# A change to a kernel

A Trainium2 kernel in Tile for eight cores. Each change is traced through the code before it is run; then its result is given, and at the end why.

## The inputs

From the reference program:

~~~python
kernel_name = 'mk_xattn_ffn_d1_seqx_r8_7d802f'
~~~

The reference program's inputs, by name, type and shape, before any split over the cores:

~~~text
x: bfloat16 [8, 56, 128]
ctx_768: bfloat16 [8, 1500, 96]
L0_xattn_Wq: bfloat16 [128, 512]
L0_xattn_Wk: bfloat16 [96, 512]
L0_xattn_Wv: bfloat16 [96, 512]
L0_xattn_Wout: bfloat16 [512, 128]
L0_xattn_bout: bfloat16 [128]
L0_ffn_clip_x: bfloat16 [1]
L0_ffn_clip_down: bfloat16 [1]
L0_ffn_w_gate: bfloat16 [352, 128]
L0_ffn_w_up: bfloat16 [352, 128]
L0_ffn_w_down: bfloat16 [128, 352]
~~~

## The kernel

This version passes the check below.

~~~python
from concourse import bass, mybir
from concourse.libnrt import PhysicalAddress, get_dma_mask_from_physical, logical_to_physical_core_id
F32 = mybir.dt.float32
BF = mybir.dt.bfloat16
FH = mybir.dt.float16
ALU = mybir.AluOpType
ACT = mybir.ActivationFunctionType
AX = mybir.AxisListType
PSUM = bass.MemoryType.PSUM
N = 56
D = 128
CD = 96
H = 8
KP = 125
NJ = 12
Q = H * N
EPS = 1e-5
MAGIC = 12582912.0
CORES = 8
def input_shard_spec():
    batch = (("core_a", "core_b", "hbm"), None, None)
    return {"x": batch, "ctx_768": batch}
def kernel(tc, ins, outs):
    nc = tc.nc
    out = outs[0]
    pool_cm = tc.tile_pool(name="sb", bufs=1)
    work_cm = tc.tile_pool(name="work", bufs=2)
    ps_sim_cm = tc.tile_pool(name="ps_sim", bufs=2, space=PSUM)
    ps_tp_cm = tc.tile_pool(name="ps_tp", bufs=3, space=PSUM)
    ps_acc_cm = tc.tile_pool(name="ps_acc", bufs=1, space=PSUM)
    with pool_cm as sb, work_cm as wk, ps_sim_cm as ps_sim, ps_tp_cm as ps_tp, ps_acc_cm as ps_acc:
        kernel(nc, tc, ins, out, sb, wk, ps_sim, ps_tp, ps_acc)
def kernel(nc, tc, ins, out, sb, wk, ps_sim, ps_tp, ps_acc):
    def T(shape, dt, name):
        return sb.tile(shape, dt, name=name, tag=name)
    def PT(shape, dt, name):
        return ps_tp.tile(shape, dt, name=name, tag="tp")
    identf = T([128, 128], F32, "identf")
    nc.gpsimd.memset(identf[:], 1.0)
    nc.gpsimd.affine_select(out=identf[:], in_=identf[:], pattern=[[-1, 128]], compare_op=ALU.is_equal,
                            fill=0.0, base=0, channel_multiplier=1)
    ident = T([128, 128], BF, "ident")
    nc.vector.tensor_copy(ident[:], identf[:])
    identh = T([128, 128], FH, "identh")
    nc.vector.tensor_copy(identh[:], identf[:])
    ones1 = T([1, 128], F32, "ones1")
    nc.vector.memset(ones1[:], 1.0)
    epsc = T([N, 1], F32, "epsc")
    nc.vector.memset(epsc[:], EPS)
    oall = T([N, 7, D], BF, "oall")
    nc.gpsimd.memset(oall[:], 0.0)
    x_sb = T([N, D], BF, "x_sb")
    nc.sync.dma_start(out=x_sb[:], in_=ins["x"][0])
    wq = T([D, 512], BF, "wq")
    nc.sync.dma_start(out=wq[:], in_=ins["L0_xattn_Wq"][:, :])
    wkk = T([CD, 512], BF, "wkk")
    nc.sync.dma_start(out=wkk[:], in_=ins["L0_xattn_Wk"][:, :])
    ctx = T([KP, NJ, CD], BF, "ctx")
    nc.scalar.dma_start(out=ctx[:], in_=ins["ctx_768"][0].rearrange("(p j) d -> p j d", j=NJ))
    wv = T([CD, 512], BF, "wv")
    nc.sync.dma_start(out=wv[:], in_=ins["L0_xattn_Wv"][:, :])
    wo = T([128, 4, 2, D], BF, "wo")
    nc.vector.memset(wo[:], 0.0)
    wo_src = ins["L0_xattn_Wout"].rearrange("(c s p) d -> s p c d", s=2, p=64)
    nc.sync.dma_start(out=wo[0:64, :, 0, :], in_=wo_src[0])
    nc.sync.dma_start(out=wo[64:128, :, 1, :], in_=wo_src[1])
    w2 = T([128, 6, D], BF, "w2")
    for k, nm in enumerate(("L0_ffn_w_gate", "L0_ffn_w_up")):
        src = ins[nm]
        nc.sync.dma_start(out=w2[:, 3 * k:3 * k + 2, :], in_=src[0:256, :].rearrange("(c p) d -> p c d", p=128))
        nc.sync.dma_start(out=w2[:, 3 * k + 2, :], in_=src[224:352, :])
    wd = T([D, 352], BF, "wd")
    nc.sync.dma_start(out=wd[:], in_=ins["L0_ffn_w_down"][:, :])
    bb = T([N, D], BF, "bb")
    nc.gpsimd.dma_start(out=bb[:], in_=ins["L0_xattn_bout"][:].partition_broadcast(N))
    clips = T([128, 2], BF, "clips")
    nc.gpsimd.dma_start(out=clips[:, 0:1], in_=ins["L0_ffn_clip_x"][:].partition_broadcast(128))
    nc.gpsimd.dma_start(out=clips[:, 1:2], in_=ins["L0_ffn_clip_down"][:].partition_broadcast(128))
    M1 = T([1, CORES, 1], F32, "M1")
    M2 = T([1, CORES, 1], F32, "M2")
    def layernorm(src, dst, nm):
        st = T([N, 6], F32, nm + "st")
        nc.vector.bn_stats(out=st[:], in_=src)
        mv = T([N, 2], F32, nm + "mv")
        nc.vector.bn_aggr(out=mv[:], in_=st[:])
        lv = T([N, 1], F32, nm + "lv")
        nc.scalar.activation(out=lv[:], in_=mv[:, 1:2], func=ACT.Ln, bias=epsc[:])
        rs = T([N, 1], F32, nm + "rs")
        nc.scalar.activation(out=rs[:], in_=lv[:], func=ACT.Exp, scale=-0.5)
        nc.vector.tensor_scalar(out=dst, in0=src, scalar1=mv[:, 0:1], scalar2=rs[:], op0=ALU.subtract, op1=ALU.mult)
    with tc.collective(replica_groups=[list(range(CORES))], shared_outs=[M1[:], M2[:], oall[:]], sems=3) as cc:
        xn = T([N, D], FH, "xn")
        layernorm(x_sb[:], xn[:], "a")
        pxn = PT([D, N], FH, "pxn")
        nc.tensor.transpose(pxn[:], xn[:], identh[0:N, 0:N])
        xnT = T([D, N], FH, "xnT")
        nc.vector.tensor_copy(xnT[:], pxn[:])
        pwk = PT([128, 4, CD], BF, "pwk")
        for c in range(4):
            nc.tensor.transpose(pwk[:, c, :], wkk[:, 128 * c:128 * c + 128], ident[0:CD, 0:CD])
        wkT = T([128, 4, CD], BF, "wkT")
        nc.scalar.copy(wkT[:], pwk[:])
        pq = PT([128, 4, N], F32, "pq")
        for c in range(4):
            nc.tensor.matmul(pq[:, c, :], lhsT=wq[:, 128 * c:128 * c + 128], rhs=xnT[:], start=True, stop=True)
        qT = T([128, 4, 2, N], FH, "qT")
        nc.gpsimd.memset(qT[:], 0.0)
        nc.vector.tensor_copy(qT[0:64, :, 0, :], pq[0:64])
        nc.vector.tensor_copy(qT[64:128, :, 1, :], pq[64:128])
        pqk = PT([CD, 4, 2 * N], F32, "pqk")
        for c in range(4):
            nc.tensor.matmul(pqk[:, c, :], lhsT=wkT[:, c, :], rhs=qT[:, c].rearrange("p s n -> p (s n)"),
                             start=True, stop=True)
        qk = T([CD, Q], FH, "qk")
        nc.vector.tensor_copy(qk[:], pqk[:].rearrange("p c n -> p (c n)"))
        ctxT = T([CD, NJ, 128], BF, "ctxT")
        for g in range(2):
            pc = PT([CD, 6, 128], BF, "pc")
            for k in range(6):
                nc.tensor.transpose(pc[:, k, 0:KP], ctx[:, 6 * g + k, :], ident[0:KP, 0:KP])
            nc.vector.tensor_copy(ctxT[:, 6 * g:6 * g + 6, 0:KP], pc[:, :, 0:KP])
        ctx1 = T([KP, NJ, 98], BF, "ctx1")
        nc.gpsimd.memset(ctx1[:], 1.0)
        nc.gpsimd.tensor_copy(ctx1[:, :, 0:CD], ctx[:])
        acc = ps_acc.tile([2 * N, 4, 97], F32, name="acc", tag="acc")
        for g in range(6):
            sp = ps_sim.tile([KP, 2, 512], F32, name="sp", tag="sp")
            for k in range(2):
                nc.tensor.matmul(sp[:, k, 0:Q], lhsT=ctxT[:, 2 * g + k, 0:KP], rhs=qk[:], start=True, stop=True)
            pr = wk.tile([KP, 2, Q], FH, name="pr", tag="pr", bufs=3)
            nc.scalar.activation(out=pr[:], in_=sp[:, :, 0:Q], func=ACT.Exp, scale=0.125)
            for k in range(2):
                j = 2 * g + k
                for c in range(4):
                    nc.tensor.matmul(acc[:, c, :], lhsT=pr[:, k, 112 * c:112 * c + 112], rhs=ctx1[:, j, 0:97],
                                     start=(j == 0 and c == 0), stop=(j == NJ - 1), skip_group_check=True)
        pwv = PT([128, 4, CD], BF, "pwv")
        for c in range(4):
            nc.tensor.transpose(pwv[:, c, :], wv[:, 128 * c:128 * c + 128], ident[0:CD, 0:CD])
        wvT = T([128, 4, CD], BF, "wvT")
        nc.vector.tensor_copy(wvT[:], pwv[:])
        wvo = T([CD, 4, 2, D], FH, "wvo")
        for g in range(2):
            pw = PT([CD, 2, 256], F32, "pw")
            for k in range(2):
                c = 2 * g + k
                nc.tensor.matmul(pw[:, k, :], lhsT=wvT[:, c, :], rhs=wo[:, c].rearrange("p s d -> p (s d)"),
                                 start=True, stop=True)
            nc.vector.tensor_copy(wvo[:, 2 * g:2 * g + 2].rearrange("p c s d -> p c (s d)"), pw[:])
        amax = T([128, 6], F32, "amax")
        nc.vector.tensor_reduce(out=amax[:], in_=w2[:], axis=AX.X, op=ALU.max, apply_absolute_value=True)
        wsc = T([128, 6], F32, "wsc")
        nc.vector.tensor_scalar(out=wsc[:], in0=amax[:], scalar1=1.0 / 127.0, scalar2=None, op0=ALU.mult)
        winv = T([128, 6], F32, "winv")
        nc.vector.reciprocal(winv[:], wsc[:])
        wt = T([128, 6, D], F32, "wt")
        w2q = T([128, 6, D], BF, "w2q")
        for c in range(6):
            nc.vector.tensor_scalar(out=wt[:, c, :], in0=w2[:, c, :], scalar1=winv[:, c:c + 1], scalar2=MAGIC,
                                    op0=ALU.mult, op1=ALU.add)
        nc.vector.tensor_scalar(out=w2q[:], in0=wt[:], scalar1=MAGIC, scalar2=None, op0=ALU.subtract)
        w2T = T([D, 6, 128], BF, "w2T")
        pw2 = PT([D, 6, 128], BF, "pw2")
        for c in range(6):
            nc.tensor.transpose(pw2[:, c, :], w2q[:, c, :], ident[:])
        nc.vector.tensor_copy(w2T[:], pw2[:])
        dmax = T([D, 1], F32, "dmax")
        nc.vector.tensor_reduce(out=dmax[:], in_=wd[:], axis=AX.X, op=ALU.max, apply_absolute_value=True)
        dsc = T([D, 1], F32, "dsc")
        nc.vector.tensor_scalar(out=dsc[:], in0=dmax[:], scalar1=1.0 / 127.0, scalar2=None, op0=ALU.mult)
        dinv = T([D, 1], F32, "dinv")
        nc.vector.reciprocal(dinv[:], dsc[:])
        dt_ = T([D, 352], F32, "dt_")
        nc.vector.tensor_scalar(out=dt_[:], in0=wd[:], scalar1=dinv[:], scalar2=MAGIC, op0=ALU.mult, op1=ALU.add)
        wdq = T([D, 352], BF, "wdq")
        nc.vector.tensor_scalar(out=wdq[:], in0=dt_[:], scalar1=MAGIC, scalar2=dsc[:], op0=ALU.subtract, op1=ALU.mult)
        pwd = PT([128, 3, D], BF, "pwd")
        for c, lo in enumerate((0, 128, 224)):
            nc.tensor.transpose(pwd[:, c, :], wdq[:, lo:lo + 128], ident[:])
        wdT = T([128, 3, D], BF, "wdT")
        nc.vector.tensor_copy(wdT[:], pwd[:])
        nc.vector.memset(wdT[0:32, 2, :], 0.0)
        ce = T([128, 2], F32, "ce")
        nc.scalar.activation(out=ce[:], in_=clips[:], func=ACT.Exp, scale=-1.0)
        ce1 = T([128, 2], F32, "ce1")
        nc.vector.tensor_scalar(out=ce1[:], in0=ce[:], scalar1=1.0, scalar2=None, op0=ALU.add)
        sg = T([128, 2], F32, "sg")
        nc.vector.reciprocal(sg[:], ce1[:])
        sc127 = T([128, 2], F32, "sc127")
        nc.vector.tensor_scalar(out=sc127[:], in0=sg[:], scalar1=1.0 / 127.0, scalar2=None, op0=ALU.mult)
        k127 = T([128, 2], F32, "k127")
        nc.vector.tensor_scalar(out=k127[:], in0=ce1[:], scalar1=127.0, scalar2=None, op0=ALU.mult)
        wscx = T([128, 6], F32, "wscx")
        nc.vector.tensor_scalar(out=wscx[:], in0=wsc[:], scalar1=sc127[:, 0:1], scalar2=None, op0=ALU.mult)
        xb = T([N, D], F32, "xb")
        nc.vector.tensor_tensor(out=xb[:], in0=x_sb[:], in1=bb[:], op=ALU.add)
        rz = T([2 * N, 4], F32, "rz")
        nc.vector.reciprocal(rz[:], acc[:, :, 96])
        on = T([2 * N, 4, CD], FH, "on")
        nc.vector.tensor_tensor(out=on[:], in0=acc[:, :, 0:CD], in1=rz[:].unsqueeze(2).to_broadcast([2 * N, 4, CD]),
                                op=ALU.mult)
        pot = PT([CD, 4, 112], FH, "pot")
        for c in range(4):
            nc.tensor.transpose(pot[:, c, :], on[:, c, :], identh[0:112, 0:112])
        ot = T([CD, 4, 112], FH, "ot")
        nc.vector.tensor_copy(ot[:], pot[:])
        py = PT([N, D], F32, "py")
        for h in range(H):
            c, s = divmod(h, 2)
            nc.tensor.matmul(py[:], lhsT=ot[:, c, N * s:N * s + N], rhs=wvo[:, c, s, :], start=(h == 0), stop=(h == H - 1))
        x1 = T([N, D], F32, "x1")
        nc.vector.tensor_tensor(out=x1[:], in0=py[:], in1=xb[:], op=ALU.add)
        x2 = T([N, D], F32, "x2")
        layernorm(x1[:], x2[:], "b")
        def chipmax(src, mine_name, M, sem, kcol, P):
            rm = T([P, 1], F32, mine_name + "rm")
            nc.vector.tensor_reduce(out=rm[:], in_=src, axis=AX.XY if len(src.shape) == 3 else AX.X, op=ALU.max,
                                    apply_absolute_value=True)
            prm = PT([1, P], F32, mine_name + "prm")
            nc.tensor.transpose(prm[:], rm[:], identf[0:P, 0:P])
            mine = T([1, 1], F32, mine_name)
            nc.vector.tensor_reduce(out=mine[:], in_=prm[:], axis=AX.X, op=ALU.max)
            inc = cc.remote_dma_broadcast_einops(M[:], mine[:], remote_sem=cc.sems[sem], repeat="R p c -> S p R c")
            cc.wait_inc(cc.sems[sem], inc, acquire=[M[:]])
            pm = PT([128, CORES], F32, mine_name + "pm")
            nc.tensor.matmul(pm[:], lhsT=ones1[:], rhs=M[:].rearrange("p r c -> p (r c)"), start=True, stop=True)
            gm = T([128, 1], F32, mine_name + "gm")
            nc.vector.tensor_reduce(out=gm[:], in_=pm[:], axis=AX.X, op=ALU.max)
            rg = T([128, 1], F32, mine_name + "rg")
            nc.vector.reciprocal(rg[:], gm[:])
            return gm, rg
        def quant(dst, src, rg, kcol, shape, nm):
            t = T(shape, F32, nm + "t")
            nc.vector.tensor_scalar(out=t[:], in0=src, scalar1=rg[:], scalar2=kcol, op0=ALU.mult, op1=ALU.mult)
            t2 = T(shape, F32, nm + "t2")
            nc.vector.tensor_scalar(out=t2[:], in0=t[:], scalar1=127.0, scalar2=-128.0, op0=ALU.min, op1=ALU.max)
            nc.vector.tensor_scalar(out=dst, in0=t2[:], scalar1=MAGIC, scalar2=MAGIC, op0=ALU.add, op1=ALU.subtract)
        px2 = PT([D, N], F32, "px2")
        nc.tensor.transpose(px2[:], x2[:], identf[0:N, 0:N])
        gm1, rg1 = chipmax(x2[:], "m1", M1, 0, None, N)
        xq = T([D, N], BF, "xq")
        quant(xq[:], px2[:], rg1, k127[:, 0:1], [D, N], "qa")
        sgu = T([128, 6], F32, "sgu")
        nc.vector.tensor_scalar(out=sgu[:], in0=wscx[:], scalar1=gm1[:], scalar2=None, op0=ALU.mult)
        pg = PT([128, 3, N], F32, "pg")
        pu = PT([128, 3, N], F32, "pu")
        for c in range(3):
            nc.tensor.matmul(pg[:, c, :], lhsT=w2T[:, c, :], rhs=xq[:], start=True, stop=True)
        for c in range(3):
            nc.tensor.matmul(pu[:, c, :], lhsT=w2T[:, 3 + c, :], rhs=xq[:], start=True, stop=True)
        sl = T([128, 3, N], F32, "sl")
        hh = T([128, 3, N], F32, "hh")
        for c in range(3):
            nc.scalar.activation(out=sl[:, c, :], in_=pg[:, c, :], func=ACT.Silu, scale=sgu[:, c:c + 1])
        for c in range(3):
            nc.vector.scalar_tensor_tensor(out=hh[:, c, :], in0=pu[:, c, :], scalar=sgu[:, 3 + c:4 + c], in1=sl[:, c, :],
                                           op0=ALU.mult, op1=ALU.mult)
        gm2, rg2 = chipmax(hh[:], "m2", M2, 1, None, 128)
        hq = T([128, 3, N], BF, "hq")
        quant(hq[:], hh[:], rg2, k127[:, 1:2], [128, 3, N], "qb")
        sh = T([128, 1], F32, "sh")
        nc.vector.tensor_scalar(out=sh[:], in0=gm2[:], scalar1=sc127[:, 1:2], scalar2=None, op0=ALU.mult)
        po = PT([N, D], F32, "po")
        for c in range(3):
            nc.tensor.matmul(po[:], lhsT=hq[:, c, :], rhs=wdT[:, c, :], start=(c == 0), stop=(c == 2))
        fin = T([N, D], BF, "fin")
        nc.vector.scalar_tensor_tensor(out=fin[:], in0=po[:], scalar=sh[0:N, :], in1=x1[:], op0=ALU.mult, op1=ALU.add)
        nc.sync.dma_start(out=out[0], in_=fin[:])
        for arm in tc.SwitchCoreId([mybir.EngineType.Pool], n=512):
            rank = arm.logical % CORES
            base = arm.logical - rank
            def phys(r):
                return logical_to_physical_core_id((base + r) % 128, arm.node_id_4 & 1, trn_type="TRN2")
            root = phys(0)
            if rank == 0:
                total = sum(bin(get_dma_mask_from_physical(phys(r), root)).count("1") for r in range(1, CORES))
                cc.wait_inc(cc.sems[2], total, acquire=[oall[:]])
            else:
                cc.remote_dma(oall[:, rank - 1, :], fin[:], remote_sem=cc.sems[2],
                              pid=PhysicalAddress.from_phys(root).pnc, routing_id=arm.pa.rid,
                              dma_engine_mask=get_dma_mask_from_physical(arm.pa.phys, root))
    nc.sync.dma_start(out=out[1:8].rearrange("b n d -> n b d"), in_=oall[:])
~~~

## The check

Each version is built for the chip and then run in the instruction-level simulator with its race detector on. The run must end, and the outputs must be finite and agree with the reference within bounds. A version can fail by a data race, a semaphore race, a deadlock, NaN or inf, wrong values, a read of memory that it has not written, or a refusal by the build. The simulator fills memory that was never written with NaN and refuses most reads of bytes that still belong to an earlier tile. Tile gives a tile its slot at its first write; tiles of one tag take their slots in the order in which the code first writes them, while other ready work may be reordered; a deadlock over slots is found when the kernel is built.

## Change 1, to the kernel above

~~~diff
--- before.py
+++ after.py
@@ -3,9 +3,11 @@
 F32 = mybir.dt.float32
 BF = mybir.dt.bfloat16
 FH = mybir.dt.float16
+I32 = mybir.dt.int32
 ALU = mybir.AluOpType
 ACT = mybir.ActivationFunctionType
 AX = mybir.AxisListType
+ENG = mybir.EngineType
 PSUM = bass.MemoryType.PSUM
 N = 56
 D = 128
@@ -13,260 +15,386 @@
 H = 8
 KP = 125
 NJ = 12
-Q = H * N
 EPS = 1e-5
 MAGIC = 12582912.0
+SHIFT = 24.0
+ZLO = 1.0
+ZHI = 60000.0
 CORES = 8
 def input_shard_spec():
     batch = (("core_a", "core_b", "hbm"), None, None)
     return {"x": batch, "ctx_768": batch}
 def kernel(tc, ins, outs):
     nc = tc.nc
-    out = outs[0]
-    pool_cm = tc.tile_pool(name="sb", bufs=1)
-    work_cm = tc.tile_pool(name="work", bufs=2)
-    ps_sim_cm = tc.tile_pool(name="ps_sim", bufs=2, space=PSUM)
-    ps_tp_cm = tc.tile_pool(name="ps_tp", bufs=3, space=PSUM)
-    ps_acc_cm = tc.tile_pool(name="ps_acc", bufs=1, space=PSUM)
-    with pool_cm as sb, work_cm as wk, ps_sim_cm as ps_sim, ps_tp_cm as ps_tp, ps_acc_cm as ps_acc:
-        kernel(nc, tc, ins, out, sb, wk, ps_sim, ps_tp, ps_acc)
-def kernel(nc, tc, ins, out, sb, wk, ps_sim, ps_tp, ps_acc):
+    sb_cm = tc.tile_pool(name="sb", bufs=1)
+    wk_cm = tc.tile_pool(name="wk", bufs=2)
+    sim_cm = tc.tile_pool(name="ps_sim", bufs=2, space=PSUM)
+    acc_cm = tc.tile_pool(name="ps_acc", bufs=2, space=PSUM)
+    tp_cm = tc.tile_pool(name="ps_tp", bufs=2, space=PSUM)
+    with sb_cm as sb, wk_cm as wk, sim_cm as ps_sim, acc_cm as ps_acc, tp_cm as ps_tp:
+        kernel(nc, tc, ins, outs[0], sb, wk, ps_sim, ps_acc, ps_tp)
+def kernel(nc, tc, ins, out, sb, wk, ps_sim, ps_acc, ps_tp):
+    pe, act, dve, pool = nc.tensor, nc.scalar, nc.vector, nc.gpsimd
     def T(shape, dt, name):
         return sb.tile(shape, dt, name=name, tag=name)
     def PT(shape, dt, name):
         return ps_tp.tile(shape, dt, name=name, tag="tp")
-    identf = T([128, 128], F32, "identf")
-    nc.gpsimd.memset(identf[:], 1.0)
-    nc.gpsimd.affine_select(out=identf[:], in_=identf[:], pattern=[[-1, 128]], compare_op=ALU.is_equal,
-                            fill=0.0, base=0, channel_multiplier=1)
-    ident = T([128, 128], BF, "ident")
-    nc.vector.tensor_copy(ident[:], identf[:])
-    identh = T([128, 128], FH, "identh")
-    nc.vector.tensor_copy(identh[:], identf[:])
-    ones1 = T([1, 128], F32, "ones1")
-    nc.vector.memset(ones1[:], 1.0)
-    epsc = T([N, 1], F32, "epsc")
-    nc.vector.memset(epsc[:], EPS)
-    oall = T([N, 7, D], BF, "oall")
-    nc.gpsimd.memset(oall[:], 0.0)
-    x_sb = T([N, D], BF, "x_sb")
-    nc.sync.dma_start(out=x_sb[:], in_=ins["x"][0])
-    wq = T([D, 512], BF, "wq")
-    nc.sync.dma_start(out=wq[:], in_=ins["L0_xattn_Wq"][:, :])
-    wkk = T([CD, 512], BF, "wkk")
-    nc.sync.dma_start(out=wkk[:], in_=ins["L0_xattn_Wk"][:, :])
-    ctx = T([KP, NJ, CD], BF, "ctx")
-    nc.scalar.dma_start(out=ctx[:], in_=ins["ctx_768"][0].rearrange("(p j) d -> p j d", j=NJ))
-    wv = T([CD, 512], BF, "wv")
-    nc.sync.dma_start(out=wv[:], in_=ins["L0_xattn_Wv"][:, :])
-    wo = T([128, 4, 2, D], BF, "wo")
-    nc.vector.memset(wo[:], 0.0)
-    wo_src = ins["L0_xattn_Wout"].rearrange("(c s p) d -> s p c d", s=2, p=64)
-    nc.sync.dma_start(out=wo[0:64, :, 0, :], in_=wo_src[0])
-    nc.sync.dma_start(out=wo[64:128, :, 1, :], in_=wo_src[1])
-    w2 = T([128, 6, D], BF, "w2")
-    for k, nm in enumerate(("L0_ffn_w_gate", "L0_ffn_w_up")):
-        src = ins[nm]
-        nc.sync.dma_start(out=w2[:, 3 * k:3 * k + 2, :], in_=src[0:256, :].rearrange("(c p) d -> p c d", p=128))
-        nc.sync.dma_start(out=w2[:, 3 * k + 2, :], in_=src[224:352, :])
-    wd = T([D, 352], BF, "wd")
-    nc.sync.dma_start(out=wd[:], in_=ins["L0_ffn_w_down"][:, :])
-    bb = T([N, D], BF, "bb")
-    nc.gpsimd.dma_start(out=bb[:], in_=ins["L0_xattn_bout"][:].partition_broadcast(N))
-    clips = T([128, 2], BF, "clips")
-    nc.gpsimd.dma_start(out=clips[:, 0:1], in_=ins["L0_ffn_clip_x"][:].partition_broadcast(128))
-    nc.gpsimd.dma_start(out=clips[:, 1:2], in_=ins["L0_ffn_clip_down"][:].partition_broadcast(128))
+    def PS(shape, dt, name):
+        return ps_sim.tile(shape, dt, name=name, tag="sp")
+    def PA(shape, dt, name):
+        return ps_acc.tile(shape, dt, name=name, tag="acc")
     M1 = T([1, CORES, 1], F32, "M1")
     M2 = T([1, CORES, 1], F32, "M2")
-    def layernorm(src, dst, nm):
-        st = T([N, 6], F32, nm + "st")
-        nc.vector.bn_stats(out=st[:], in_=src)
-        mv = T([N, 2], F32, nm + "mv")
-        nc.vector.bn_aggr(out=mv[:], in_=st[:])
-        lv = T([N, 1], F32, nm + "lv")
-        nc.scalar.activation(out=lv[:], in_=mv[:, 1:2], func=ACT.Ln, bias=epsc[:])
-        rs = T([N, 1], F32, nm + "rs")
-        nc.scalar.activation(out=rs[:], in_=lv[:], func=ACT.Exp, scale=-0.5)
-        nc.vector.tensor_scalar(out=dst, in0=src, scalar1=mv[:, 0:1], scalar2=rs[:], op0=ALU.subtract, op1=ALU.mult)
-    with tc.collective(replica_groups=[list(range(CORES))], shared_outs=[M1[:], M2[:], oall[:]], sems=3) as cc:
+    oall = T([N, 7, D], BF, "oall")
+    dve.memset(oall[:], 0.0)
+    x_sb = T([N, D], BF, "x_sb")
+    wq = T([D, 512], BF, "wq")
+    wkk = T([CD, 512], BF, "wkk")
+    ctx = T([KP, NJ, CD], BF, "ctx")
+    wv = T([CD, 512], BF, "wv")
+    wo = T([128, 4, 2, D], BF, "wo")
+    w2 = T([128, 6, D], BF, "w2")
+    wd = T([D, 352], BF, "wd")
+    bb = T([N, D], BF, "bb")
+    clips = T([128, 2], BF, "clips")
+    with tc.collective(replica_groups=[list(range(CORES))], shared_outs=[M1[:], M2[:], oall[:]], sems=3) as cc, \
+            tc.manual_schedule(engines={ENG.PE, ENG.Activation, ENG.DVE, ENG.Pool, ENG.SP}):
+        nc.sync.dma_start(out=x_sb[:], in_=ins["x"][0])
+        ctx_src = ins["ctx_768"][0].rearrange("(p j) d -> p j d", j=NJ)
+        act.dma_start(out=wkk[:], in_=ins["L0_xattn_Wk"][:, :])
+        nc.sync.dma_start(out=wq[:], in_=ins["L0_xattn_Wq"][:, :])
+        act.dma_start(out=ctx[:, 0:6, :], in_=ctx_src[:, 0:6, :])
+        nc.sync.dma_start(out=ctx[:, 6:12, :], in_=ctx_src[:, 6:12, :])
+        nc.sync.dma_start(out=wv[:], in_=ins["L0_xattn_Wv"][:, :])
+        wo_src = ins["L0_xattn_Wout"].rearrange("(c s p) d -> s p c d", s=2, p=64)
+        epsc = T([N, 1], F32, "epsc")
+        dve.memset(epsc[:], EPS)
+        act.preload_act_table_set("natural_log_exp_and_others")
+        warm = T([128, 512], BF, "warm")
+        dve.memset(warm[:], 0.0)
+        dve.memset(wo[:], 0.0)
+        nc.sync.dma_start(out=wo[0:64, :, 0, :], in_=wo_src[0])
+        nc.sync.dma_start(out=wo[64:128, :, 1, :], in_=wo_src[1])
+        for k, nm in enumerate(("L0_ffn_w_gate", "L0_ffn_w_up")):
+            src = ins[nm]
+            nc.sync.dma_start(out=w2[:, 3 * k:3 * k + 2, :], in_=src[0:256, :].rearrange("(c p) d -> p c d", p=128))
+            nc.sync.dma_start(out=w2[:, 3 * k + 2, :], in_=src[224:352, :])
+        nc.sync.dma_start(out=wd[:], in_=ins["L0_ffn_w_down"][:, :])
+        identf = T([128, 128], F32, "identf")
+        pool.memset(identf[:], 1.0)
+        pool.affine_select(out=identf[:], in_=identf[:], pattern=[[-1, 128]], compare_op=ALU.is_equal,
+                           fill=0.0, base=0, channel_multiplier=1)
+        pool.dma_start(out=bb[:], in_=ins["L0_xattn_bout"][:].partition_broadcast(N))
+        pool.dma_start(out=clips[:, 0:1], in_=ins["L0_ffn_clip_x"][:].partition_broadcast(128))
+        pool.dma_start(out=clips[:, 1:2], in_=ins["L0_ffn_clip_down"][:].partition_broadcast(128))
+        qT = T([128, 4, 2, N], FH, "qT")
+        dve.memset(qT[:], 0.0)
+        ctxT = T([CD + 1, NJ, KP], BF, "ctxT")
+        dve.memset(ctxT[CD:CD + 1, :, :], 1.0)
+        qk = T([CD + 1, 4, 2 * N], FH, "qk")
+        dve.memset(qk[CD:CD + 1, :, :], -SHIFT)
+        ones1 = T([1, 128], F32, "ones1")
+        dve.memset(ones1[:], 1.0)
+        ones112 = T([112, 1], F32, "ones112")
+        dve.memset(ones112[:], 1.0)
+        ident = T([128, 128], BF, "ident")
+        dve.tensor_copy(ident[:], identf[:])
+        identh = T([128, 128], FH, "identh")
+        dve.tensor_copy(identh[:], identf[:])
+        ctx1 = T([KP, NJ, 98], BF, "ctx1")
+        pool.memset(ctx1[:, :, CD:98], 1.0)
+        wps = PS([128, 2, 512], F32, "wps")
+        for k in range(6):
+            pe.matmul(wps[:, k % 2, :], lhsT=warm[:, 0:128], rhs=warm[:], start=True, stop=True)
+        st = T([N, 6], F32, "st")
+        dve.bn_stats(out=st[:], in_=x_sb[:])
+        mv = T([N, 2], F32, "mv")
+        dve.bn_aggr(out=mv[:], in_=st[:])
+        lv = T([N, 1], F32, "lv")
+        act.activation(out=lv[:], in_=mv[:, 1:2], func=ACT.Ln, bias=epsc[:])
+        rs = T([N, 1], F32, "rs")
+        act.activation(out=rs[:], in_=lv[:], func=ACT.Exp, scale=-0.5)
         xn = T([N, D], FH, "xn")
-        layernorm(x_sb[:], xn[:], "a")
-        pxn = PT([D, N], FH, "pxn")
-        nc.tensor.transpose(pxn[:], xn[:], identh[0:N, 0:N])
-        xnT = T([D, N], FH, "xnT")
-        nc.vector.tensor_copy(xnT[:], pxn[:])
+        dve.tensor_scalar(out=xn[:], in0=x_sb[:], scalar1=mv[:, 0:1], scalar2=rs[:], op0=ALU.subtract, op1=ALU.mult)
         pwk = PT([128, 4, CD], BF, "pwk")
         for c in range(4):
-            nc.tensor.transpose(pwk[:, c, :], wkk[:, 128 * c:128 * c + 128], ident[0:CD, 0:CD])
+            pe.transpose(pwk[:, c, :], wkk[:, 128 * c:128 * c + 128], ident[0:CD, 0:CD])
         wkT = T([128, 4, CD], BF, "wkT")
-        nc.scalar.copy(wkT[:], pwk[:])
+        act.copy(wkT[:], pwk[:])
+        pxn = PT([D, N], FH, "pxn")
+        pe.transpose(pxn[:], xn[:], identh[0:N, 0:N])
+        xnT = T([D, N], FH, "xnT")
+        dve.tensor_copy(xnT[:], pxn[:])
+        def ctx_group(g):
+            pc = PS([CD, 4, 128], BF, "pc")
+            for k in range(4):
+                pe.transpose(pc[:, k, 0:KP], ctx[:, 4 * g + k, :], ident[0:KP, 0:KP])
+            return pc
+        pc0 = ctx_group(0)
+        act.copy(ctxT[0:CD, 0:4, :], pc0[:, :, 0:KP])
         pq = PT([128, 4, N], F32, "pq")
         for c in range(4):
-            nc.tensor.matmul(pq[:, c, :], lhsT=wq[:, 128 * c:128 * c + 128], rhs=xnT[:], start=True, stop=True)
-        qT = T([128, 4, 2, N], FH, "qT")
-        nc.gpsimd.memset(qT[:], 0.0)
-        nc.vector.tensor_copy(qT[0:64, :, 0, :], pq[0:64])
-        nc.vector.tensor_copy(qT[64:128, :, 1, :], pq[64:128])
-        pqk = PT([CD, 4, 2 * N], F32, "pqk")
+            pe.matmul(pq[:, c, :], lhsT=wq[:, 128 * c:128 * c + 128], rhs=xnT[:], start=True, stop=True)
+        pc1 = ctx_group(1)
+        dve.tensor_copy(qT[0:64, :, 0, :], pq[0:64])
+        act.copy(qT[64:128, :, 1, :], pq[64:128])
+        pqk = [PT([CD, 2, 2 * N], F32, "pqk%d" % hf) for hf in range(2)]
         for c in range(4):
-            nc.tensor.matmul(pqk[:, c, :], lhsT=wkT[:, c, :], rhs=qT[:, c].rearrange("p s n -> p (s n)"),
-                             start=True, stop=True)
-        qk = T([CD, Q], FH, "qk")
-        nc.vector.tensor_copy(qk[:], pqk[:].rearrange("p c n -> p (c n)"))
-        ctxT = T([CD, NJ, 128], BF, "ctxT")
-        for g in range(2):
-            pc = PT([CD, 6, 128], BF, "pc")
-            for k in range(6):
-                nc.tensor.transpose(pc[:, k, 0:KP], ctx[:, 6 * g + k, :], ident[0:KP, 0:KP])
-            nc.vector.tensor_copy(ctxT[:, 6 * g:6 * g + 6, 0:KP], pc[:, :, 0:KP])
-        ctx1 = T([KP, NJ, 98], BF, "ctx1")
-        nc.gpsimd.memset(ctx1[:], 1.0)
-        nc.gpsimd.tensor_copy(ctx1[:, :, 0:CD], ctx[:])
-        acc = ps_acc.tile([2 * N, 4, 97], F32, name="acc", tag="acc")
-        for g in range(6):
-            sp = ps_sim.tile([KP, 2, 512], F32, name="sp", tag="sp")
-            for k in range(2):
-                nc.tensor.matmul(sp[:, k, 0:Q], lhsT=ctxT[:, 2 * g + k, 0:KP], rhs=qk[:], start=True, stop=True)
-            pr = wk.tile([KP, 2, Q], FH, name="pr", tag="pr", bufs=3)
-            nc.scalar.activation(out=pr[:], in_=sp[:, :, 0:Q], func=ACT.Exp, scale=0.125)
-            for k in range(2):
-                j = 2 * g + k
-                for c in range(4):
-                    nc.tensor.matmul(acc[:, c, :], lhsT=pr[:, k, 112 * c:112 * c + 112], rhs=ctx1[:, j, 0:97],
-                                     start=(j == 0 and c == 0), stop=(j == NJ - 1), skip_group_check=True)
-        pwv = PT([128, 4, CD], BF, "pwv")
-        for c in range(4):
-            nc.tensor.transpose(pwv[:, c, :], wv[:, 128 * c:128 * c + 128], ident[0:CD, 0:CD])
+            pe.matmul(pqk[c // 2][:, c % 2, :], lhsT=wkT[:, c, :], rhs=qT[:, c].rearrange("p s n -> p (s n)"),
+                      start=True, stop=True)
+        dve.tensor_copy(qk[0:CD, 0:2, :], pqk[0][:])
+        act.copy(ctxT[0:CD, 4:8, :], pc1[:, :, 0:KP])
+        pc2 = ctx_group(2)
+        dve.tensor_copy(qk[0:CD, 2:4, :], pqk[1][:])
+        dve.tensor_copy(ctxT[0:CD, 8:12, :], pc2[:, :, 0:KP])
+        pool.tensor_copy(ctx1[:, 0:6, 0:CD], ctx[:, 0:6, :])
+        pool.tensor_copy(ctx1[:, 6:12, 0:CD], ctx[:, 6:12, :])
+        def sims(hf, g):
+            sp = PS([KP, 2, 512], F32, "sp")
+            for k in range(4):
+                pe.matmul(sp[:, k // 2, 224 * (k % 2):224 * (k % 2) + 224], lhsT=ctxT[:, 4 * g + k, :],
+                          rhs=qk[:, 2 * hf:2 * hf + 2, :].rearrange("p c n -> p (c n)"), start=True, stop=True)
+            pr = wk.tile([KP, 2, 448], FH, name="pr", tag="pr", bufs=3)
+            act.activation(out=pr[:], in_=sp[:, :, 0:448], func=ACT.Exp, scale=0.125)
+            return pr
+        def pv(acc, pr, g):
+            for k in range(4):
+                j = 4 * g + k
+                for c in range(2):
+                    lo = 224 * (k % 2) + 112 * c
+                    pe.matmul(acc[:, c, :], lhsT=pr[:, k // 2, lo:lo + 112], rhs=ctx1[:, j, 0:97],
+                              start=(j == 0 and c == 0), stop=(j == NJ - 1), skip_group_check=True)
+        on = T([112, 4, CD], FH, "on")
+        ot = T([CD, 4, 112], FH, "ot")
+        rz = T([112, 4], F32, "rz")
+        zc = T([112, 4], F32, "zc")
+        bad = T([112, 4], F32, "bad")
+        def normalize(acc, hf, check=True):
+            sl = slice(2 * hf, 2 * hf + 2)
+            dve.reciprocal(rz[:, sl], acc[:, :, CD])
+            dve.tensor_tensor(out=on[:, sl, :], in0=acc[:, :, 0:CD],
+                              in1=rz[:, sl].unsqueeze(2).to_broadcast([112, 2, CD]), op=ALU.mult)
+            pot = PT([CD, 2, 112], FH, "pot")
+            for c in range(2):
+                pe.transpose(pot[:, c, :], on[:, 2 * hf + c, :], identh[0:112, 0:112])
+            if check:
+                dve.tensor_scalar(out=zc[:, sl], in0=acc[:, :, CD], scalar1=ZHI, scalar2=None, op0=ALU.min)
+                dve.scalar_tensor_tensor(out=bad[:, sl], in0=zc[:, sl], scalar=ZLO, in1=acc[:, :, CD],
+                                         op0=ALU.max, op1=ALU.not_equal)
+            dve.tensor_copy(ot[:, sl, :], pot[:])
         wvT = T([128, 4, CD], BF, "wvT")
-        nc.vector.tensor_copy(wvT[:], pwv[:])
-        wvo = T([CD, 4, 2, D], FH, "wvo")
-        for g in range(2):
+        wvo = T([CD, 8, D + 2], FH, "wvo")
+        wvm = T([CD, 8], F32, "wvm")
+        def fold_v():
+            pwv = PT([128, 4, CD], BF, "pwv")
+            for c in range(4):
+                pe.transpose(pwv[:, c, :], wv[:, 128 * c:128 * c + 128], ident[0:CD, 0:CD])
+            dve.tensor_copy(wvT[:], pwv[:])
+        def fold_o(g):
             pw = PT([CD, 2, 256], F32, "pw")
             for k in range(2):
-                c = 2 * g + k
-                nc.tensor.matmul(pw[:, k, :], lhsT=wvT[:, c, :], rhs=wo[:, c].rearrange("p s d -> p (s d)"),
-                                 start=True, stop=True)
-            nc.vector.tensor_copy(wvo[:, 2 * g:2 * g + 2].rearrange("p c s d -> p c (s d)"), pw[:])
+                pe.matmul(pw[:, k, :], lhsT=wvT[:, 2 * g + k, :], rhs=wo[:, 2 * g + k].rearrange("p s d -> p (s d)"),
+                          start=True, stop=True)
+            dve.tensor_copy(wvo[:, 4 * g:4 * g + 4, 0:D], pw[:].rearrange("p k (s d) -> p (k s) d", s=2))
+            dve.tensor_reduce(out=wvm[:, 4 * g:4 * g + 4], in_=wvo[:, 4 * g:4 * g + 4, 0:D], axis=AX.X, op=ALU.add)
+            pool.tensor_scalar(out=wvo[:, 4 * g:4 * g + 4, D], in0=wvm[:, 4 * g:4 * g + 4], scalar1=-1.0 / D, scalar2=None,
+                               op0=ALU.mult)
+        def project(py, hf):
+            for h in range(4 * hf, 4 * hf + 4):
+                c, s = divmod(h, 2)
+                pe.matmul(py[:], lhsT=ot[:, c, N * s:N * s + N], rhs=wvo[:, h, 0:D + 1], start=(h == 0), stop=(h == H - 1))
+        xb = T([N, D], F32, "xb")
+        xbs = T([N, 1], F32, "xbs")
+        xbm = T([N, 1], F32, "xbm")
+        x1 = T([N, D], F32, "x1")
+        nm = T([N, 1], F32, "nm")
+        xc = T([N, D], F32, "xc")
+        sq = T([N, D], F32, "sq")
+        ss = T([N, 1], F32, "ss")
+        lv2 = T([N, 1], F32, "lv2")
+        rs2 = T([N, 1], F32, "rs2")
+        rm0 = T([N, 1], F32, "rm0")
+        rm1 = T([N, 1], F32, "rm1")
+        def residual_ln(py):
+            act.activation(out=nm[:], in_=py[:, D:D + 1], func=ACT.Identity, bias=xbm[:])
+            dve.tensor_tensor(out=x1[:], in0=py[:, 0:D], in1=xb[:], op=ALU.add)
+            act.activation(out=sq[:], in_=x1[:], func=ACT.Square, bias=nm[:], accum_out=ss[:])
+            dve.tensor_scalar(out=xc[:], in0=x1[:], scalar1=nm[:], scalar2=None, op0=ALU.add)
+            act.activation(out=lv2[:], in_=ss[:], func=ACT.Ln, bias=epsc[:], scale=1.0 / D)
+            act.activation(out=rs2[:], in_=lv2[:], func=ACT.Exp, scale=-0.5)
+            dve.tensor_reduce(out=rm0[:], in_=xc[:], axis=AX.X, op=ALU.max, apply_absolute_value=True)
+        def rowmax():
+            dve.tensor_tensor(out=rm1[:], in0=rm0[:], in1=rs2[:], op=ALU.mult)
         amax = T([128, 6], F32, "amax")
-        nc.vector.tensor_reduce(out=amax[:], in_=w2[:], axis=AX.X, op=ALU.max, apply_absolute_value=True)
         wsc = T([128, 6], F32, "wsc")
-        nc.vector.tensor_scalar(out=wsc[:], in0=amax[:], scalar1=1.0 / 127.0, scalar2=None, op0=ALU.mult)
         winv = T([128, 6], F32, "winv")
-        nc.vector.reciprocal(winv[:], wsc[:])
         wt = T([128, 6, D], F32, "wt")
         w2q = T([128, 6, D], BF, "w2q")
+        w2T = T([D, 6, 128], BF, "w2T")
+        def gu_scale():
+            dve.tensor_reduce(out=amax[:], in_=w2[:], axis=AX.X, op=ALU.max, apply_absolute_value=True)
+            dve.tensor_scalar(out=wsc[:], in0=amax[:], scalar1=1.0 / 127.0, scalar2=None, op0=ALU.mult)
+            dve.reciprocal(winv[:], wsc[:])
+        def gu_quant(c):
+            dve.tensor_scalar(out=wt[:, c, :], in0=w2[:, c, :], scalar1=winv[:, c:c + 1], scalar2=MAGIC,
+                              op0=ALU.mult, op1=ALU.add)
+        def gu_round():
+            dve.tensor_scalar(out=w2q[:], in0=wt[:], scalar1=MAGIC, scalar2=None, op0=ALU.subtract)
+        dmax = T([D, 1], F32, "dmax")
+        dsc = T([D, 1], F32, "dsc")
+        dinv = T([D, 1], F32, "dinv")
+        dt_ = T([D, 352], F32, "dt_")
+        wdq = T([D, 352], BF, "wdq")
+        wdT = T([128, 3, D], BF, "wdT")
+        ce = T([128, 2], F32, "ce")
+        ce1 = T([128, 2], F32, "ce1")
+        sg = T([128, 2], F32, "sg")
+        srow = T([1, 2, 128], F32, "srow")
+        def clip_consts():
+            act.activation(out=ce[:], in_=clips[:], func=ACT.Exp, scale=-1.0)
+            pool.tensor_scalar(out=ce1[:], in0=ce[:], scalar1=1.0, scalar2=127.0, op0=ALU.add, op1=ALU.mult)
+            dve.reciprocal(sg[:], ce1[:])
+            pool.tensor_scalar(out=srow[:, 0, :], in0=ones1[:], scalar1=sg[0:1, 0:1], scalar2=None, op0=ALU.mult)
+            pool.tensor_scalar(out=srow[:, 1, :], in0=ones1[:], scalar1=sg[0:1, 1:2], scalar2=None, op0=ALU.mult)
+        acc0 = PA([112, 2, 97], F32, "acc0")
+        p0 = sims(0, 0)
+        p1 = sims(0, 1)
+        fold_v()
+        pv(acc0, p0, 0)
+        p2 = sims(0, 2)
+        fold_o(0)
+        pv(acc0, p1, 1)
+        p3 = sims(1, 0)
+        fold_o(1)
+        pv(acc0, p2, 2)
+        clip_consts()
+        gu_scale()
+        p4 = sims(1, 1)
+        normalize(acc0, 0)
+        acc1 = PA([112, 2, 97], F32, "acc1")
+        pv(acc1, p3, 0)
         for c in range(6):
-            nc.vector.tensor_scalar(out=wt[:, c, :], in0=w2[:, c, :], scalar1=winv[:, c:c + 1], scalar2=MAGIC,
-                                    op0=ALU.mult, op1=ALU.add)
-        nc.vector.tensor_scalar(out=w2q[:], in0=wt[:], scalar1=MAGIC, scalar2=None, op0=ALU.subtract)
-        w2T = T([D, 6, 128], BF, "w2T")
-        pw2 = PT([D, 6, 128], BF, "pw2")
+            gu_quant(c)
+        p5 = sims(1, 2)
+        gu_round()
+        pool.tensor_tensor(out=xb[:], in0=x_sb[:], in1=bb[:], op=ALU.add)
+        dve.tensor_reduce(out=xbs[:], in_=xb[:], axis=AX.X, op=ALU.add)
+        pool.tensor_scalar(out=xbm[:], in0=xbs[:], scalar1=-1.0 / D, scalar2=None, op0=ALU.mult)
+        pv(acc1, p4, 1)
+        py = PA([N, D + 1], F32, "py")
+        project(py, 0)
+        pv(acc1, p5, 2)
+        normalize(acc1, 1)
+        project(py, 1)
+        pbad = PT([1, 4], F32, "pbad")
+        pe.matmul(pbad[:], lhsT=ones112[:], rhs=bad[:], start=True, stop=True)
+        residual_ln(py)
+        flag = T([1, 1], I32, "flag")
+        dve.tensor_reduce(out=flag[:], in_=pbad[:], axis=AX.X, op=ALU.max)
+        rowmax()
+        pw2 = PS([D, 8, 128], BF, "pw2")
         for c in range(6):
-            nc.tensor.transpose(pw2[:, c, :], w2q[:, c, :], ident[:])
-        nc.vector.tensor_copy(w2T[:], pw2[:])
-        dmax = T([D, 1], F32, "dmax")
-        nc.vector.tensor_reduce(out=dmax[:], in_=wd[:], axis=AX.X, op=ALU.max, apply_absolute_value=True)
-        dsc = T([D, 1], F32, "dsc")
-        nc.vector.tensor_scalar(out=dsc[:], in0=dmax[:], scalar1=1.0 / 127.0, scalar2=None, op0=ALU.mult)
-        dinv = T([D, 1], F32, "dinv")
-        nc.vector.reciprocal(dinv[:], dsc[:])
-        dt_ = T([D, 352], F32, "dt_")
-        nc.vector.tensor_scalar(out=dt_[:], in0=wd[:], scalar1=dinv[:], scalar2=MAGIC, op0=ALU.mult, op1=ALU.add)
-        wdq = T([D, 352], BF, "wdq")
-        nc.vector.tensor_scalar(out=wdq[:], in0=dt_[:], scalar1=MAGIC, scalar2=dsc[:], op0=ALU.subtract, op1=ALU.mult)
-        pwd = PT([128, 3, D], BF, "pwd")
-        for c, lo in enumerate((0, 128, 224)):
-            nc.tensor.transpose(pwd[:, c, :], wdq[:, lo:lo + 128], ident[:])
-        wdT = T([128, 3, D], BF, "wdT")
-        nc.vector.tensor_copy(wdT[:], pwd[:])
-        nc.vector.memset(wdT[0:32, 2, :], 0.0)
-        ce = T([128, 2], F32, "ce")
-        nc.scalar.activation(out=ce[:], in_=clips[:], func=ACT.Exp, scale=-1.0)
-        ce1 = T([128, 2], F32, "ce1")
-        nc.vector.tensor_scalar(out=ce1[:], in0=ce[:], scalar1=1.0, scalar2=None, op0=ALU.add)
-        sg = T([128, 2], F32, "sg")
-        nc.vector.reciprocal(sg[:], ce1[:])
-        sc127 = T([128, 2], F32, "sc127")
-        nc.vector.tensor_scalar(out=sc127[:], in0=sg[:], scalar1=1.0 / 127.0, scalar2=None, op0=ALU.mult)
-        k127 = T([128, 2], F32, "k127")
-        nc.vector.tensor_scalar(out=k127[:], in0=ce1[:], scalar1=127.0, scalar2=None, op0=ALU.mult)
-        wscx = T([128, 6], F32, "wscx")
-        nc.vector.tensor_scalar(out=wscx[:], in0=wsc[:], scalar1=sc127[:, 0:1], scalar2=None, op0=ALU.mult)
-        xb = T([N, D], F32, "xb")
-        nc.vector.tensor_tensor(out=xb[:], in0=x_sb[:], in1=bb[:], op=ALU.add)
-        rz = T([2 * N, 4], F32, "rz")
-        nc.vector.reciprocal(rz[:], acc[:, :, 96])
-        on = T([2 * N, 4, CD], FH, "on")
-        nc.vector.tensor_tensor(out=on[:], in0=acc[:, :, 0:CD], in1=rz[:].unsqueeze(2).to_broadcast([2 * N, 4, CD]),
-                                op=ALU.mult)
-        pot = PT([CD, 4, 112], FH, "pot")
-        for c in range(4):
-            nc.tensor.transpose(pot[:, c, :], on[:, c, :], identh[0:112, 0:112])
-        ot = T([CD, 4, 112], FH, "ot")
-        nc.vector.tensor_copy(ot[:], pot[:])
-        py = PT([N, D], F32, "py")
-        for h in range(H):
-            c, s = divmod(h, 2)
-            nc.tensor.matmul(py[:], lhsT=ot[:, c, N * s:N * s + N], rhs=wvo[:, c, s, :], start=(h == 0), stop=(h == H - 1))
-        x1 = T([N, D], F32, "x1")
-        nc.vector.tensor_tensor(out=x1[:], in0=py[:], in1=xb[:], op=ALU.add)
+            pe.transpose(pw2[:, c, :], w2q[:, c, :], ident[:])
+        act.copy(w2T[:], pw2[:, 0:6, :])
+        unsafe = nc.values_load(flag[0:1, 0:1], engines=[ENG.PE, ENG.Activation, ENG.DVE])
+        with tc.If(unsafe > 0, preferred_fallthrough_block=False):
+            mx2 = T([112, 4, 2], F32, "mx2")
+            mx = T([112, 4], F32, "mx")
+            mrow = T([112, 4, CD + 1], FH, "mrow")
+            dve.memset(mrow[:], 0.0)
+            for c in range(4):
+                ma = PS([112, 2, 512], F32, "ma")
+                for k in range(2):
+                    pe.matmul(ma[:, k, 0:500], lhsT=qk[0:CD, c, :], start=True, stop=True,
+                              rhs=ctxT[0:CD, 4 * k:4 * k + 4, :].rearrange("p j n -> p (j n)"))
+                dve.tensor_reduce(out=mx2[:, c, 0:1], in_=ma[:, :, 0:500], axis=AX.XY, op=ALU.max)
+                mb = PS([112, 512], F32, "mb")
+                pe.matmul(mb[:, 0:500], lhsT=qk[0:CD, c, :], start=True, stop=True,
+                          rhs=ctxT[0:CD, 8:12, :].rearrange("p j n -> p (j n)"))
+                dve.tensor_reduce(out=mx2[:, c, 1:2], in_=mb[:, 0:500], axis=AX.X, op=ALU.max)
+            dve.tensor_reduce(out=mx[:], in_=mx2[:], axis=AX.X, op=ALU.max)
+            dve.tensor_scalar(out=mrow[:, :, CD], in0=mx[:], scalar1=-1.0, scalar2=None, op0=ALU.mult)
+            pmr = PT([CD + 1, 4, 112], FH, "pmr")
+            for c in range(4):
+                pe.transpose(pmr[:, c, :], mrow[:, c, :], identh[0:112, 0:112])
+            dve.tensor_copy(qk[CD:CD + 1, :, :], pmr[CD:CD + 1, :, :])
+            pyb = None
+            for hf in range(2):
+                accb = PA([112, 2, 97], F32, "accb%d" % hf)
+                for g in range(3):
+                    pv(accb, sims(hf, g), g)
+                normalize(accb, hf, check=False)
+            pyb = PA([N, D + 1], F32, "pyb")
+            project(pyb, 0)
+            project(pyb, 1)
+            residual_ln(pyb)
+            rowmax()
+        def broadcast_max(rm, P, name, M, sem):
+            prm = PT([1, P], F32, name + "p")
+            pe.transpose(prm[:], rm[:], identf[0:P, 0:P])
+            mine = T([1, 1], F32, name)
+            dve.tensor_reduce(out=mine[:], in_=prm[:], axis=AX.X, op=ALU.max)
+            inc = cc.remote_dma_broadcast_einops(M[:], mine[:], remote_sem=cc.sems[sem], repeat="R p c -> S p R c")
+            return inc
+        def chip_scale(name, M, sem, inc):
+            cc.wait_inc(cc.sems[sem], inc, acquire=[M[:]])
+            pm = PT([128, CORES], F32, name + "pm")
+            pe.matmul(pm[:], lhsT=srow[:, sem, :], rhs=M[:].rearrange("p r c -> p (r c)"), start=True, stop=True)
+            sx = T([128, 1], F32, name + "sx")
+            dve.tensor_reduce(out=sx[:], in_=pm[:], axis=AX.X, op=ALU.max)
+            inv = T([128, 1], F32, name + "inv")
+            dve.reciprocal(inv[:], sx[:])
+            return sx, inv
+        def quant(dst, src, inv, shape, name):
+            t = T(shape, F32, name + "t")
+            dve.tensor_scalar(out=t[:], in0=src, scalar1=inv[:], scalar2=127.0, op0=ALU.mult, op1=ALU.min)
+            t2 = T(shape, F32, name + "t2")
+            dve.tensor_scalar(out=t2[:], in0=t[:], scalar1=-128.0, scalar2=MAGIC, op0=ALU.max, op1=ALU.add)
+            dve.tensor_scalar(out=dst, in0=t2[:], scalar1=MAGIC, scalar2=None, op0=ALU.subtract)
+        inc1 = broadcast_max(rm1, N, "m1", M1, 0)
         x2 = T([N, D], F32, "x2")
-        layernorm(x1[:], x2[:], "b")
-        def chipmax(src, mine_name, M, sem, kcol, P):
-            rm = T([P, 1], F32, mine_name + "rm")
-            nc.vector.tensor_reduce(out=rm[:], in_=src, axis=AX.XY if len(src.shape) == 3 else AX.X, op=ALU.max,
-                                    apply_absolute_value=True)
-            prm = PT([1, P], F32, mine_name + "prm")
-            nc.tensor.transpose(prm[:], rm[:], identf[0:P, 0:P])
-            mine = T([1, 1], F32, mine_name)
-            nc.vector.tensor_reduce(out=mine[:], in_=prm[:], axis=AX.X, op=ALU.max)
-            inc = cc.remote_dma_broadcast_einops(M[:], mine[:], remote_sem=cc.sems[sem], repeat="R p c -> S p R c")
-            cc.wait_inc(cc.sems[sem], inc, acquire=[M[:]])
-            pm = PT([128, CORES], F32, mine_name + "pm")
-            nc.tensor.matmul(pm[:], lhsT=ones1[:], rhs=M[:].rearrange("p r c -> p (r c)"), start=True, stop=True)
-            gm = T([128, 1], F32, mine_name + "gm")
-            nc.vector.tensor_reduce(out=gm[:], in_=pm[:], axis=AX.X, op=ALU.max)
-            rg = T([128, 1], F32, mine_name + "rg")
-            nc.vector.reciprocal(rg[:], gm[:])
-            return gm, rg
-        def quant(dst, src, rg, kcol, shape, nm):
-            t = T(shape, F32, nm + "t")
-            nc.vector.tensor_scalar(out=t[:], in0=src, scalar1=rg[:], scalar2=kcol, op0=ALU.mult, op1=ALU.mult)
-            t2 = T(shape, F32, nm + "t2")
-            nc.vector.tensor_scalar(out=t2[:], in0=t[:], scalar1=127.0, scalar2=-128.0, op0=ALU.min, op1=ALU.max)
-            nc.vector.tensor_scalar(out=dst, in0=t2[:], scalar1=MAGIC, scalar2=MAGIC, op0=ALU.add, op1=ALU.subtract)
+        dve.tensor_scalar(out=x2[:], in0=xc[:], scalar1=rs2[:], scalar2=None, op0=ALU.mult)
         px2 = PT([D, N], F32, "px2")
-        nc.tensor.transpose(px2[:], x2[:], identf[0:N, 0:N])
-        gm1, rg1 = chipmax(x2[:], "m1", M1, 0, None, N)
+        pe.transpose(px2[:], x2[:], identf[0:N, 0:N])
+        act.preload_act_table_set("silu_and_others")
+        sx, inv1 = chip_scale("a", M1, 0, inc1)
         xq = T([D, N], BF, "xq")
-        quant(xq[:], px2[:], rg1, k127[:, 0:1], [D, N], "qa")
+        quant(xq[:], px2[:], inv1, [D, N], "qa")
         sgu = T([128, 6], F32, "sgu")
-        nc.vector.tensor_scalar(out=sgu[:], in0=wscx[:], scalar1=gm1[:], scalar2=None, op0=ALU.mult)
-        pg = PT([128, 3, N], F32, "pg")
-        pu = PT([128, 3, N], F32, "pu")
-        for c in range(3):
-            nc.tensor.matmul(pg[:, c, :], lhsT=w2T[:, c, :], rhs=xq[:], start=True, stop=True)
-        for c in range(3):
-            nc.tensor.matmul(pu[:, c, :], lhsT=w2T[:, 3 + c, :], rhs=xq[:], start=True, stop=True)
+        dve.tensor_scalar(out=sgu[:], in0=wsc[:], scalar1=sx[:], scalar2=None, op0=ALU.mult)
+        pgu = PS([128, 2, 512], F32, "pgu")
+        for k in range(2):
+            for c in range(3):
+                pe.matmul(pgu[:, k, N * c:N * c + N], lhsT=w2T[:, 3 * k + c, :], rhs=xq[:], start=True, stop=True)
         sl = T([128, 3, N], F32, "sl")
         hh = T([128, 3, N], F32, "hh")
         for c in range(3):
-            nc.scalar.activation(out=sl[:, c, :], in_=pg[:, c, :], func=ACT.Silu, scale=sgu[:, c:c + 1])
+            act.activation(out=sl[:, c, :], in_=pgu[:, 0, N * c:N * c + N], func=ACT.Silu, scale=sgu[:, c:c + 1])
         for c in range(3):
-            nc.vector.scalar_tensor_tensor(out=hh[:, c, :], in0=pu[:, c, :], scalar=sgu[:, 3 + c:4 + c], in1=sl[:, c, :],
-                                           op0=ALU.mult, op1=ALU.mult)
-        gm2, rg2 = chipmax(hh[:], "m2", M2, 1, None, 128)
+            dve.scalar_tensor_tensor(out=hh[:, c, :], in0=pgu[:, 1, N * c:N * c + N], scalar=sgu[:, 3 + c:4 + c],
+                                     in1=sl[:, c, :], op0=ALU.mult, op1=ALU.mult)
+        rmh = T([128, 1], F32, "rmh")
+        dve.tensor_reduce(out=rmh[:], in_=hh[:], axis=AX.XY, op=ALU.max, apply_absolute_value=True)
+        inc2 = broadcast_max(rmh, 128, "m2", M2, 1)
+        dve.tensor_reduce(out=dmax[:], in_=wd[:], axis=AX.X, op=ALU.max, apply_absolute_value=True)
+        dve.tensor_scalar(out=dsc[:], in0=dmax[:], scalar1=1.0 / 127.0, scalar2=None, op0=ALU.mult)
+        dve.reciprocal(dinv[:], dsc[:])
+        pool.tensor_scalar(out=dt_[:], in0=wd[:], scalar1=dinv[:], scalar2=MAGIC, op0=ALU.mult, op1=ALU.add)
+        pool.tensor_scalar(out=wdq[:], in0=dt_[:], scalar1=MAGIC, scalar2=dsc[:], op0=ALU.subtract, op1=ALU.mult)
+        pwd = PT([128, 3, D], BF, "pwd")
+        for c, lo in enumerate((0, 128, 224)):
+            pe.transpose(pwd[:, c, :], wdq[:, lo:lo + 128], ident[:])
+        act.copy(wdT[:], pwd[:])
+        pool.memset(wdT[0:32, 2, :], 0.0)
+        sh, inv2 = chip_scale("b", M2, 1, inc2)
         hq = T([128, 3, N], BF, "hq")
-        quant(hq[:], hh[:], rg2, k127[:, 1:2], [128, 3, N], "qb")
-        sh = T([128, 1], F32, "sh")
-        nc.vector.tensor_scalar(out=sh[:], in0=gm2[:], scalar1=sc127[:, 1:2], scalar2=None, op0=ALU.mult)
+        quant(hq[:], hh[:], inv2, [128, 3, N], "qb")
         po = PT([N, D], F32, "po")
         for c in range(3):
-            nc.tensor.matmul(po[:], lhsT=hq[:, c, :], rhs=wdT[:, c, :], start=(c == 0), stop=(c == 2))
+            pe.matmul(po[:], lhsT=hq[:, c, :], rhs=wdT[:, c, :], start=(c == 0), stop=(c == 2))
         fin = T([N, D], BF, "fin")
-        nc.vector.scalar_tensor_tensor(out=fin[:], in0=po[:], scalar=sh[0:N, :], in1=x1[:], op0=ALU.mult, op1=ALU.add)
-        nc.sync.dma_start(out=out[0], in_=fin[:])
-        for arm in tc.SwitchCoreId([mybir.EngineType.Pool], n=512):
+        dve.scalar_tensor_tensor(out=fin[:], in0=po[:], scalar=sh[0:N, :], in1=x1[:], op0=ALU.mult, op1=ALU.add)
+        for arm in tc.SwitchCoreId([ENG.Pool], n=512):
             rank = arm.logical % CORES
             base = arm.logical - rank
             def phys(r):
@@ -279,4 +407,5 @@
                 cc.remote_dma(oall[:, rank - 1, :], fin[:], remote_sem=cc.sems[2],
                               pid=PhysicalAddress.from_phys(root).pnc, routing_id=arm.pa.rid,
                               dma_engine_mask=get_dma_mask_from_physical(arm.pa.phys, root))
+    nc.sync.dma_start(out=out[0], in_=fin[:])
     nc.sync.dma_start(out=out[1:8].rearrange("b n d -> n b d"), in_=oall[:])
~~~

### Trace

1. Hunks in order.
 - Constants: `Q` is dropped; `SHIFT`, `ZLO`, `ZHI`, `I32`, `ENG` are added.
 - Pools: ps_sim bufs=2 (tag sp), ps_acc bufs=2 (tag acc), ps_tp bufs=2 (tag tp, formerly 3).
 - All input tiles are declared before the collective. The DMAs move inside it, under `tc.manual_schedule`.
 - `ctxT` and `qk` gain row 96. `wps` warm-up matmuls are added. Attention is split into halves, `acc0`/`acc1`.
 - `wvo` gains a column at index 128. The second layernorm is rewritten in `residual_ln`.
 - `bad`, `flag`, `values_load` and a `tc.If` fallback are added.
 - `chipmax` is split into `broadcast_max` and `chip_scale`, with scales folded into `srow`. `pgu` replaces `pg`/`pu`.
 - The down-weight work moves between the second broadcast and its wait. The out[0] store moves behind the collective.

2. PSUM space. The largest sp tile is `[KP, 2, 512]` F32, 4096 B, two banks; two slots take 4 banks. acc tiles are 2·97·4 = 776 B, and py is 129·4 = 516 B, one bank each, so 2 banks. The largest tp tile is `pw`, 2·256·4 = 2048 B, one bank; two slots take 2 banks. The total is exactly 8 banks, the figure the Trainium skill's PSUM page gives.

3. Does tag sp cycle? First writes run wps, pc0, pc1, pc2, then six sp, pw2. pc1 takes the slot of wps, which nobody reads. pc2 takes pc0's slot; `act.copy(ctxT[0:CD, 0:4, :], ...)` is written earlier. The first sp takes pc1's, whose copy to 4:8 stands earlier. Each sp is read by its Exp inside `sims`. pw2 is copied before the If. No later access of an owner stands behind its successor, so this order has no cycle.

4. Tag tp with two slots. pwk is copied at once; pq takes its slot. pqk0 takes pxn's, already copied to xnT. pqk1 takes pq's, and both qT copies stand before the pqk matmuls. The tightest place is px2, which lives until `quant(xq...)`. After m1p and px2 comes apm, which takes m1p's slot, freed by the `mine` reduce. m2p comes after the reduce of apm and after quant, pwd needs only the slot that m2p does not hold, bpm comes after m2p's `mine` reduce, and po after `act.copy(wdT...)`. It closes.

5. Tags acc and pr. acc1 is first written after `normalize(acc0, 0)`. py takes acc0's slot, whose four readers, the two check reads included, are already issued. In the If, accb0 takes acc1's slot, accb1 takes py's after `residual_ln(py)`, and pyb takes accb0's after its normalize. For pr with three slots, p3 needs p0, consumed by `pv(acc0, p0, 0)` before; p4 needs p1, consumed before p3; p5 needs p2, consumed before p4. Every wait points backwards.

6. Accumulation flags. In `pv`, j=0,c=0 starts; j=0,c=1 has start=False on columns whose bits were just cleared, so it overwrites; j=1..11 add. Does py's group, open while `pv(acc1, p5, 2)` runs, lose bits? acc1 is in a different bank, its start was issued at j=0, and `project(py, 1)` begins at h=4 with start=False. The Trainium skill's PSUM page limits clearing to one bank, so py keeps its sum. In sp and pgu every group is a single matmul on its own columns, so a clear removes bits but no data.

7. Row 96. `dve.memset(ctxT[CD:CD + 1, :, :], 1.0)` and `qk` at -24 start on partition 96, a quadrant start. The copies write only `0:CD`. K is 97, so scores are s-24, and Exp gives e^(s/8-3). The common factor divides out through column 96 of ctx1, set by `pool.memset(ctx1[:, :, CD:98], 1.0)`. A uniform row of 1500 positions gives Z near 75, inside 1..60000.

8. Is `bad` fully written before `pbad`? hf=0 fills columns 0:2, hf=1 fills 2:4, both with check=True, ahead of the matmul. max(min(Z,60000),1) != Z is 1 only outside the range. The comparison has one PSUM input and one SBUF input starting on partition 0. `flag` is int32, holding 0 or 1, loaded for PE, Activation and DVE. Those are the only engines the branch uses: memset, matmul, reduce, Exp, normalize without check, project, residual_ln. No remote traffic stands inside, so cores may take different branches without missing a signal.

9. Fallback operands: `ctxT[0:CD, 4k:4k+4, :]` flattens to 4·125 = 500 contiguous columns, one bank. pmr row 96 carries -max and is copied to qk row 96, same partition. If the branch is skipped, x1, rs2, xc and rm1 come from the first pass; no later read depends on a branch-only tile.

10. Second layernorm. Column D of wvo is -1/128 times the row sum, on Pool from SBUF. `py[:, D]` is then minus the mean of py, and adding xbm gives minus the mean of x1. `sq` accumulates (x1+nm)^2 in ss; Ln with scale 1/D and Exp -0.5 give rs2. rm1 = max|xc|·rs2 equals max|x2|, since rs2 is positive. fp16 rounding of the mean column is about 2^-11 of a small mean.

11. Scales. ce1 = (1+e^-c)·127, sg = sigmoid/127, srow broadcasts it over 128 columns of partition 0. pm[p,r] = sg·M[r]; its max is gm·sigmoid/127, so inv is 127(1+e^-c)/gm, the old `rg * k127`. sgu = wsc·sx equals the old wscx·gm1, and sh is sx of "b". Rounding still stores +MAGIC to fp32 before subtracting.

12. Pool operands: xb, wvm, xbs, ce, ones1, wd, dt_, wdT are all SBUF; no Pool instruction touches PSUM. wdT rows 0:32 of block 2 are zeroed after the ACT copy, cancelling the repeated rows 224..255. The wo memset precedes its DMAs.

13. Semaphores. sems 0, 1 and 2 each keep one producer kind and one wait. `inc1` and `inc2` pass from broadcast to the matching wait, with every send ahead of its own wait, so cores cannot wait on each other in a ring. M1, M2 and oall remain shared_outs. The out[0] store only reads fin, as the remote send does.

14. Activation sets: Ln, Exp, Identity, Square and Copy run before the silu preload. Only Silu and Copy follow it, and the Trainium skill's ScalarE page puts copy in every set.

15. The riskiest new access is the write to qk row 96 and the slot reuse inside the `tc.If`. It is closed by py's last reads standing in `residual_ln(py)` before the branch, and by the branch's engines matching `engines=[ENG.PE, ENG.Activation, ENG.DVE]`. No fault was found, so the forecast is a pass; the remaining doubt is the builder's handling of manual order around the branch.

Verdict before the run: it passes the check (chance of passing: 77 in 100).

### Result

The version passed the check.

## Why change 1 passed

A near version deadlocked:

~~~text
concourse.bass_interp.DeadlockException: Deadlock detected!
Tile ma_450 (needed by I-445, BassTileConditionalBlock from kernel.py::299) is waiting for a slot of tag 'sp' of pool 'ps_sim' (bufs=2); only 1 of that tag's slots is held (by pw2_433), but this control-flow block can't start until as many are free as its body uses.
If the tiles on a line above must be live at the same time, raise bufs= for their tag or give some of them another tag.
Core 0, ins I-608, InstMatmult from kernel.py::333 deadlocked waiting for instruction I-606, InstTensorTensor from kernel.py::227 to complete in instruction I-608
[cut]
~~~

From that version to this one:

~~~diff
--- before.py
+++ after.py
@@ -296,4 +296,5 @@
         for c in range(6):
             pe.transpose(pw2[:, c, :], w2q[:, c, :], ident[:])
+        act.copy(w2T[:], pw2[:, 0:6, :])
         unsafe = nc.values_load(flag[0:1, 0:1], engines=[ENG.PE, ENG.Activation, ENG.DVE])
         with tc.If(unsafe > 0, preferred_fallthrough_block=False):
@@ -356,5 +357,4 @@
         px2 = PT([D, N], F32, "px2")
         pe.transpose(px2[:], x2[:], identf[0:N, 0:N])
-        act.copy(w2T[:], pw2[:, 0:6, :])
         act.preload_act_table_set("silu_and_others")
         sx, inv1 = chip_scale("a", M1, 0, inc1)
~~~

The place most likely to break is tag `sp` of `ps_sim` (bufs=2) at `tc.If(unsafe > 0, ...)`. The body takes `ma`, `mb` and the `sp` tiles of `sims` from that tag. `pw2`, written just before the branch, takes one of the two slots.

The message states the rule: a control-flow block "can't start until as many are free as its body uses". So slots are demanded when the block starts, not only when each tile inside is written.

What keeps it right is `act.copy(w2T[:], pw2[:, 0:6, :])`, printed before `values_load` and the If. It is the only read of `pw2`, so the slot is released before the block asks for it.

The near version has that copy after the branch, behind `pe.transpose(px2[:], ...)`. There the block waits for the slot held by `pw2_433`. The copy that would free it stands behind the block under `tc.manual_schedule`, and its engine, Activation, is among those the block uses. That closes the cycle, as the message's `ma_450` and `pw2_433` show. The further line pairing I-608 with I-606 is likely a consequence. The fallback's own numbers are not shown by this message.

On a chip. No chip run of this version is shown, and a pass in the simulator leaves that open.

The trace in hindsight. Step 3 decided it with "pw2 is copied before the If", the fact that separates the two versions. It argued from slot order among successive tiles; the whole-block demand for free slots is missing, and its list ends at `pw2`, before `ma`, `mb` and `pgu`.

Step 15 ranked the branch's slot reuse correctly but closed it through `py` and the engine list, not through the `w2T` copy.

Step 11 is false in "Rounding still stores +MAGIC to fp32": the old `quant` added and subtracted MAGIC in one instruction; only the weight paths stored the sum in `wt` and `dt_`. The new `quant` stores it in `t2`.

Step 8 is false in "holding 0 or 1": the matmul with `ones112` sums `bad` over 112 rows, so `flag` holds the largest of four counts, anything from 0 to 112. The test `unsafe > 0` gives the same branch either way.

The result settles the doubt over manual order around the branch for the checker. Whether the fallback arm ran is not shown.

To carry over. When a manually scheduled Tile kernel gains a conditional block, count the slots of each tag its body uses and, where none is to spare, check that every earlier tile of that tag which the body does not itself use has its last read before the block, not after it, or raise bufs= or give it another tag.
